# A change to a kernel

A Trainium2 kernel in Tile. Each change is traced through the code before it is run; then its result is given, and at the end why.

## The inputs

The reference program's inputs, by name, type and shape:

~~~text
x: float32 [16, 128, 1024]
ctx_4096: float32 [16, 128, 1024]
mask_SxS2_bk0: bool [128, 128]
L0_xattn_w_q: float32 [1024, 1024]
L0_xattn_w_k: float32 [256, 1024]
L0_xattn_w_v: float32 [256, 1024]
L0_xattn_w_out: float32 [1024, 1024]
L0_ffn_w12: float32 [2048, 1024]
L0_ffn_b12: float32 [2048]
L0_ffn_w3: float32 [1024, 1024]
L0_ffn_b3: float32 [1024]
~~~

## The kernel

This version passes the check below. Parts that the changes do not touch are left out, as marked.

~~~python
import itertools
from collections import deque
from contextlib import ExitStack
import concourse.bass as bass
import concourse.tile as tile
from concourse import mybir
from concourse.bass import ds, ts
from concourse.masks import make_identity
from concourse._compat import with_exitstack
F32 = mybir.dt.float32
U8 = mybir.dt.uint8
AF = mybir.ActivationFunctionType
ALU = mybir.AluOpType
AX = mybir.AxisListType
ENGINES = mybir.EngineType
PSUM = bass.MemoryType.PSUM
P = 128
D = 1024
KC = D // P
HC = KC // 2
B = 16
S = 128
G = 8
GH = 2
GL = 4
HPG = 4
DH = 32
KV = G * DH
NT = B // 2
# ... lines 30 to 42 left out
RIGHT = [
# ... lines 44 to 60 left out
NBLOCK, NPROD, LEAD = 8, 26, 10
class Stream:
    def __init__(self):
        self.work, self.debt = deque(), 0.0
    def add(self, *gens):
        self.work.extend(gens)
    def run(self, cost):
        self.debt += cost
        while self.work and self.debt > 0:
            gen = self.work[0]
            try:
                self.debt -= next(gen)
            except StopIteration:
                self.work.remove(gen)
        if not self.work:
            self.debt = 0.0
# ... lines 77 to 82 stand in the diff
        self.give(credit)
    def give(self, n):
        self.credit += n
        while self.work and self.work[0][0] <= self.credit:
            cost, fn = self.work.popleft()
            self.credit -= cost
            fn()
    def finish(self):
        self.give(100)
@with_exitstack
def xattn_ffn_kernel(
    ctx: ExitStack,
    tc: tile.TileContext,
    x: bass.AP,
    xT: bass.AP,
    ctxT: bass.AP,
    mask: bass.AP,
    wkv: bass.AP,
    wq: bass.AP,
    wq_rows: bass.AP,
    wo: bass.AP,
# ... lines 104 to 108 left out
):
    nc = tc.nc
    ctx.enter_context(tc.manual_schedule(engines={ENGINES.PE}))
# ... lines 112 to 116 left out
    def unit(shape, name):
        return units.tile([P, *shape], F32, tag="unit", name=name)
    def temp(shape, name):
        return temps.tile([P, *shape], F32, tag="tmp", name=name)
    def bank(name):
        return psum.tile([P, 512], F32, tag="ps", name=name)
# ... lines 123 to 126 left out
    keep = const.tile([P, S], U8, tag="keep", name="keep")
    drop = const.tile([P, S], F32, tag="drop", name="drop")
    b12_sb = const.tile([P, 2 * KC], F32, tag="b12", name="b12_sb")
    nc.scalar.preload_act_table_set("natural_log_exp_and_others")
    def load(src, shape, name, eng=nc.sync):
        t = unit(shape, name)
        eng.dma_start(t, src)
        return t
    def chain(ps, pairs, cost=0.87, start=True, stop=True):
        for i, (lhsT, rhs) in enumerate(pairs):
            nc.tensor.matmul(
                ps, lhsT, rhs, start=start and i == 0, stop=stop and i == len(pairs) - 1,
                skip_group_check=True,
            )
            yield cost
    def mean_var(xt, dst, name):
        st = small.tile([P, 2, nc.vector.BN_STATS_DIM], F32, tag="st", name=f"st_{name}")
        for h in range(2):
            nc.vector.bn_stats(st[:, h, :], xt[:, ts(h, 512)])
        mv = small.tile([P, 2], F32, tag="mv", name=f"mv_{name}")
        nc.vector.bn_aggr(mv, st)
        nc.vector.tensor_copy(dst, mv)
    def inv_std(mr, name):
        n = mr.shape[2]
        v, t = (small.tile([P, NT], F32, tag=f"inv_std{i}", name=f"is{i}_{name}", bufs=2)[:, :n] for i in range(2))
        y = mr[:, 1, :]
        nc.gpsimd.tensor_scalar(v, y, EPS, None, ALU.add)
        nc.scalar.activation(t, v, AF.Ln)
        nc.scalar.activation(y, t, AF.Exp, scale=-0.5)
        nc.gpsimd.tensor_mul(t, y, y)
        nc.gpsimd.tensor_mul(t, t, v)
        nc.gpsimd.tensor_scalar(t, t, -0.5, 1.5, ALU.mult, ALU.add)
        nc.gpsimd.tensor_mul(y, y, t)
    def seven_right(block, name, late):
        R, raw = {}, {}
        def blk(h, c):
            def fn():
                raw[h, c] = [block(2 * h + e, c) for e in range(2)]
                if (h, c) != (0, 1):
                    R[{(0, 0): 1, (1, 0): 2, (1, 1): 3}[h, c]] = raw[h, c]
            return 2, fn
        def diff(i, a, b, eng, out=None):
            def fn():
                t = out() if out else [unit([2, 512], f"{name}_T{i}_{e}") for e in range(2)]
                for e in range(2):
                    eng.tensor_sub(t[e], a()[e], b()[e])
                R[i] = t
            return (0 if out else 2), fn
        return R, [
            blk(0, 0), blk(0, 1),
            diff(5, lambda: raw[0, 1], lambda: raw[0, 0], nc.vector), blk(1, 1),
            diff(6, lambda: raw[1, 1], lambda: R[5], nc.vector), blk(1, 0),
            diff(7, lambda: raw[1, 1], lambda: raw[0, 1], late, out=lambda: raw[0, 1]),
            diff(4, lambda: raw[1, 0], lambda: R[6], late),
        ]
    def left_sums(*operands):
        made = []
        for ((A11, A12), (A21, A22)), name in operands:
            Sm = [unit([2, HC, P], f"{name}_S{i}") for i in range(2)]
            n = HC // len(A11)
            S1, S2, S3, S4 = ([Sm[i // 2][:, i % 2, ts(e, n)] for e in range(HC // n)] for i in range(4))
            made.append({1: A11, 2: A12, 3: S4, 4: A22, 5: S1, 6: S2, 7: S3, "A21": A21})
        for op, out, a, b in (("+", 5, "A21", 4), ("-", 6, 5, 1), ("-", 7, 1, "A21"), ("-", 3, 2, 6)):
            for A in made:
                for e in range(len(A[out])):
                    put(nc.gpsimd, A[out][e], A[a][e], op, A[b][e])
        return made
    def product(A, R, i):
        chunks = [piece[:, c, :] for piece in A[i] for c in range(piece.shape[1])]
        return [(chunk, R[i][c // 2][:, c % 2, :]) for c, chunk in enumerate(chunks)]
    def seven(A, R, name, done, hook=lambda j: None, order=(1, 5, 6, 2, 7, 3, 4)):
        banks = {}
        parted = order[1] == 2
        for j, i in enumerate(order):
            k = {2: 2 if parted else 1, 3: 5, 4: 7}.get(i, i)
            if i == k:
                banks[k] = bank(f"{name}_b{k}")
            yield from chain(banks[k], product(A, R, i), start=i == k, stop=parted and i == 1 or i not in (1, 5, 7))
            if i == 1:
                p1 = temp([512], f"{name}_p1")
                nc.scalar.copy(p1, banks[1])
            if i == 6:
                u1 = temp([512], f"{name}_u1")
                nc.vector.tensor_add(u1, banks[6], p1)
                u3 = temp([512], f"{name}_u3")
                nc.vector.tensor_add(u3, banks[5], u1)
            if i == 2:
                done((0, 0), p1 if parted else None, banks[k])
            if i == 7:
                done((1, 1), u3, banks[7])
            if i == 3:
                done((0, 1), u1, banks[5])
            if i == 4:
                done((1, 0), u1, banks[7])
            hook(j + 1)
    def put(eng, out, a, op, b):
        (eng.tensor_add if op == "+" else eng.tensor_sub)(out, a, b)
    class Right:
        def __init__(self, block, name):
            self.v, self.block, self.name = {}, block, name
            self.order = []
            for r in (r for _, r, _, _ in PRODUCTS):
                self.need(r)
        def need(self, r):
            if r in self.order:
                return
            if r >= NBLOCK:
                a, _, b = RIGHT[r - NBLOCK]
                self.need(a)
                self.need(b)
            self.order.append(r)
        def advance(self, count):
            for r in self.order[len(self.v) : max(count, 0)]:
# ... lines 240 to 243 left out
                self.v[r] = unit([2, 512], f"{self.name}_R{r}")
                put(nc.vector, self.v[r], self.v[a], op, self.v[b])
    class Left:
        def __init__(self, blocks, name):
            self.v, self.name = list(blocks), name
        def advance(self, due):
            while (i := len(self.v) - 16) < len(LEFT) and LEFT_DUE[i] <= due:
                if i % 4 == 0:
                    self.group = unit([4, 2, P], f"{self.name}_L{i // 4}")
                a, op, b = LEFT[i]
                t = self.group[:, i % 4]
                put(nc.vector, t, self.v[a], op, self.v[b])
                self.v.append(t)
    def bilinear(A, R, name, hook, direct):
        sign = {n: -1 if n in NEGATIVE else 1 for _, _, _, n in PRODUCTS if n is not None}
        left = {n: len(TERMS.get(n, ())) + (n in sign) for n in {*sign, *TERMS}}
        banks, have = {}, {}
        def term(n, t, s, psum=False, own=False):
# ... lines 262 to 268 left out
            (a, sa, keep), b, sb = have.pop(n), t, s
            out = a if keep else temp([512], f"{name}_n{n}")
            if sa == sb:
                nc.vector.tensor_add(out, b, a)
            elif sa > 0:
# ... lines 274 to 277 left out
            if left[n] == 0:
                value(n, *have.pop(n)[:2])
# ... lines 280 to 284 left out
        def evict(n, ps):
            if n in TERMS and (n in have or n < NBLOCK):
                term(n, ps, sign[n], psum=True)
                return
            t = temp([512], f"{name}_c{n}")
            nc.scalar.copy(t, ps)
            if n in TERMS:
                term(n, t, sign[n], own=True)
            else:
                value(n, t, sign[n])
        for i, (l, r, k, n) in enumerate(PRODUCTS):
            start = k not in banks
            if start:
                banks[k] = bank(f"{name}_b{k}")
            stop = not any(k == p[2] for p in PRODUCTS[i + 1 :])
            yield from chain(banks[k], [(A.v[l][:, c, :], R.v[r][:, c, :]) for c in range(2)], start=start, stop=stop)
            if n is not None and (n in TERMS or any(n == m for t in TERMS.values() for m, _ in t)):
                evict(n, banks[k])
# ... lines 303 to 309 stand in the diff
    def tick():
        for item in list(later):
            item[0] -= 1
            if item[0] <= 0:
                later.remove(item)
                stream.work.appendleft(item[1])
    def load_xs(t):
        xs[t] = load(x[t], [D], f"xs_{t}")
    def stats(t):
        mean_var(xs.pop(t), mr[t // NT][:, :, t % NT], f"a{t}")
    def turn_V(T, c, r, t):
        pt = bank(f"vt_{T}_{c}_{r}").rearrange("p (t k) -> p t k", t=4)
        for i in range(4):
            nc.tensor.transpose(pt[:, i, :], t[:, ts(i, S)], ident)
            yield 0.17
        if (T, c) not in V:
            V[T, c] = unit([4, KV], f"V_{T}_{c}")
        nc.scalar.copy(V[T, c][:, :, ts(r, P)], pt)
    def key_home(T, c, r):
# ... lines 329 to 338 stand in the diff
    def centre(i):
        ws, rows = raw_q[i], rows_in.pop(i)
        total = small.tile([P, 4], F32, tag="wm_sum", name=f"wm_sum_{i}", bufs=2)
        spread = temp([HC, P], f"wm_{i}")
        for r in range(4):
            nc.scalar.activation(rows[r], rows[r], AF.Identity, accum_out=total[:, r : r + 1])
            nc.scalar.activation(spread[:, r], ident, AF.Identity, scale=total[:, r : r + 1])
        yield 0.0
        ps = bank(f"wm_{i}").rearrange("p (r f) -> p r f", r=HC)
        nc.tensor.matmul(ps, mean_of, spread, start=True, stop=True)
# ... lines 349 to 408 stand in the diff
        T, (c, i) = t // NT, divmod(t % NT, 4)
        toks, rstd = ts(i, S), mr[T][:, 1, t % NT : t % NT + 1]
        ps = [bank(f"s_{t}_{gh}_{gl}").rearrange("p (h k) -> p h k", h=HPG) for gl in range(GL)]
        for j in range(HPG):
# ... lines 413 to 419 stand in the diff
        for two in range(2):
            nmax = small.tile([P, 2, HPG], F32, tag="nmax", name=f"nmax_{t}_{gh}_{two}")
            for e in range(2):
                s = ps[2 * two + e]
                nc.vector.scalar_tensor_tensor(
                    s, s, rstd, drop.unsqueeze(1).to_broadcast([P, HPG, S]), ALU.mult, ALU.add,
                )
                nc.vector.tensor_reduce(nmax[:, e], s, AX.X, ALU.max, negate=True)
            total = small.tile([P, 2, HPG], F32, tag="sum", name=f"sum_{t}_{gh}_{two}")
            for e in range(2):
                gl = 2 * two + e
                p = temp([HPG, S], f"p_{t}_{gh}_{gl}")
                for j in range(HPG):
                    nc.scalar.activation(
                        p[:, j, :], ps[gl][:, j, :], AF.Exp, bias=nmax[:, e, j : j + 1],
                        accum_out=total[:, e, j : j + 1],
                    )
                numbers.append(p)
            inv = small.tile([P, 2, HPG], F32, tag="inv", name=f"inv_{t}_{gh}_{two}")
            nc.vector.reciprocal(inv, total)
            for e in range(2):
                p = numbers[2 * two + e]
                nc.gpsimd.tensor_mul(p, p, inv[:, e].unsqueeze(2).to_broadcast([P, HPG, S]))
        return numbers
    def flip(bt, gh, gl, p):
        pt = bank(f"pt_{bt}_{gh}_{gl}").rearrange("p (h k) -> p h k", h=HPG)
        for j in range(HPG):
            nc.tensor.transpose(pt[:, j, :], p[:, j, :], ident)
        pT = temp([HPG, S], f"pT_{bt}_{gh}_{gl}")
        nc.vector.tensor_copy(pT, pt)
        return pT
    def values(t, gh, pTs):
        T, (c, i) = t // NT, divmod(t % NT, 4)
        if gh == 0:
            OT[t] = unit([KC, S], f"OT_{t}")
        o = bank(f"o_{t}_{gh}").rearrange("p (h k) -> p h k", h=HPG)
        for gl in range(GL):
            nc.tensor.matmul(
                o[ds(gl * DH, DH), :, :], V[T, c][:, i, ts(gh * GL + gl, DH)], pTs[gl],
                start=True, stop=True,
            )
        nc.scalar.copy(OT[t][:, ts(gh, HPG), :], o)
        if gh == GH - 1 and t < B - 2:
            spilled[t] = tc.dram_tile([P, KC, S], F32, name=f"OT_dram_{t}")
            nc.sync.dma_start(spilled[t], OT.pop(t))
    x1_dram, xn_dram, xnT = {}, {}, {}
    def load_pair(r):
        for t in (2 * r, 2 * r + 1):
            if t in spilled:
# ... lines 469 to 474 stand in the diff
    def into(xp):
        def done(rc, s, ps):
            part = xp[rc[0]][:, ts(rc[1], 512)]
            if s is not None:
                nc.gpsimd.tensor_add(part, part, s)
# ... lines 480 to 491 stand in the diff
                next(after["norm"])
            if r == B // 2 - 1:
                follow(-1, j)
        yield from seven(left_in.pop(r), wo_R, f"O{r}", into(xp), hook)
        after[r] = xp
    after, last = {}, {}
    def settle(*rs, on=None):
        n = 2 * len(rs)
        xs = [xp for r in rs for xp in after.pop(r)]
        mf = small.tile([P, 3, 4], F32, tag="mrf", name=f"mr_f{rs[0]}", bufs=4)[:, :, :n]
        for i in range(n):
            mean_var(xs[i], mf[:, :2, i], f"f{rs[0]}_{i}")
            yield
        inv_std(mf, f"f{rs[0]}")
        if on is nc.scalar:
            nc.vector.scalar_tensor_tensor(mf[:, 2, :], mf[:, 0, :], -1.0, mf[:, 1, :], ALU.mult, ALU.mult)
        for i in range(n):
            t = 2 * rs[0] + i
            xn = unit([D], f"xn_{t}")
            mean, rstd, shift = (mf[:, e, i : i + 1] for e in range(3))
            if on is nc.scalar:
# ... lines 513 to 515 left out
            xn_dram[t] = tc.dram_tile([P, D], F32, name=f"xn_dram_{t}")
            nc.sync.dma_start(xn_dram[t], xn)
            if t >= NT:
                nc.vector.tensor_add(xs[i], xs[i], last["b3"])
            x1_dram[t] = tc.dram_tile([P, D], F32, name=f"x1_dram_{t}")
            nc.sync.dma_start(x1_dram[t], xs[i])
            yield
    xn_in = {}
    def load_xn(t):
        xn_in[t] = load(xn_dram[t], [D], f"xnr_{t}")
    def turn(t):
        col, j = divmod(t, 4)
        if j == 0:
            for q in range(4):
                xnT[q, col] = unit([2, 512], f"xnT_{q}_{col}")
        xn = xn_in.pop(t)
        for h in range(2):
            pt = bank(f"xt_{t}_{h}").rearrange("p (c k) -> p c k", c=HC)
            for c in range(HC):
                nc.tensor.transpose(pt[:, c, :], xn[:, ts(h * HC + c, P)], ident)
                yield 0.17
            for i in range(2):
# ... lines 538 to 549 stand in the diff
        load_c(nc.sync, 0, 0, slice(0, 1))
        load_w(nc.scalar, 0, 0)
        load_c(nc.scalar, 0, 0, slice(1, 2))
        load_w(nc.sync, 1, 0)
        load_c(nc.sync, 1, 0)
        load_w(nc.sync, 2, 0)
        load_c(nc.scalar, 2, 0)
        load_w(nc.sync, 3, 0)
        load_c(nc.scalar, 3, 0)
        for q in range(4):
            load_w(nc.sync, q, 1)
        for q, c in ((0, 1), (1, 1), (2, 1), (3, 1)):
            load_c(nc.sync if q % 2 else nc.scalar, q, c)
        nc.sync.dma_start(b12_sb, b12)
        nc.sync.dma_start(keep, mask)
    warm = bank("warm")
    for _ in range(6):
        nc.tensor.matmul(warm[:, :P], mean_of, mean_of, start=True, stop=True)
    raw_q[0] = [load(wq[0, q], [4, 2, P], f"wq_0_{q}") for q in range(4)]
    load_rows(0)
    def loader(src, name):
        return lambda q, c: load(src[q, c], [2, 512], f"{name}_{q}_{c}")
    ctx_R, ctx_work = zip(*(
# ... lines 573 to 618 stand in the diff
            for g in list(live):
                for _ in range(n):
                    try:
                        yield next(g)
                    except StopIteration:
# ... lines 624 to 647 stand in the diff
            stream.run(share * 0.15)
            pTs = []
            for gl in range(GL):
                if pending is not None:
                    pTs.append(flip(*pending[:2], gl, pending[2][gl]))
                stream.run(share * 0.15)
            if pending is not None:
                ready = (*pending[:2], pTs)
            pending = (t, gh, p)
        if T == 0:
            stream.finish()
    stream.run(3.0)
    values(*ready)
    stream.run(5.0)
    pTs = []
    for gl in range(GL):
        pTs.append(flip(*pending[:2], gl, pending[2][gl]))
        stream.run(2.5)
    stream.finish()
    values(*pending[:2], pTs)
    plan = {}
    def at(n, j, fn, *args):
        plan.setdefault((max(n, -1), j if n >= -1 else 1), []).append((fn, args))
    def follow(n, j):
# ... lines 672 to 679 stand in the diff
    X, XI = {}, {}
    def outer_right(i, h, c):
        B11, B12, B21, B22 = (xnT.get((2 * K + h, 2 * C + c)) for K in range(2) for C in range(2))
        x = X.setdefault(i, {})
        if i == 5:
            x[h, c] = B11
            nc.vector.tensor_sub(B11, B12, B11)
        elif i == 6:
            x[h, c] = unit([2, 512], f"X6_{h}_{c}")
            nc.vector.tensor_sub(x[h, c], B22, X[5][h, c])
        elif i == 7:
            x[h, c] = B12
            nc.vector.tensor_sub(B12, B22, B12)
        elif i == 4:
            x[h, c] = B21
            nc.vector.tensor_sub(B21, B21, X[6][h, c])
        else:
            x[h, c] = {1: B11, 2: B21, 3: B22}[i]
    def inner_right(i, k):
        x, r = X[i], XI.setdefault(i, {})
# ... lines 700 to 702 left out
        a, b = {5: (x[0, 1], x[0, 0]), 6: (x[1, 1], r.get(5)), 7: (x[1, 1], x[0, 1]), 4: (x[1, 0], r.get(6))}[k]
        r[k] = x[0, 1] if k == 7 and i in (7, 4) else unit([2, 512], f"X{i}_T{k}")
        nc.vector.tensor_sub(r[k], a, b)
    quarter, outer, inner, S_dram = {}, {}, {}, {}
    def load_quarter(g, R, K):
        quarter[g, R, K] = load(w12[g, R, K], [2, 2, 2, P], f"w_{g}_{R}{K}")
    def outer_sum(g, i):
        w = {(R, K): quarter.get((g, R, K)) for R in range(2) for K in range(2)}
        out, x, op, y = {
            5: (w[1, 1], w[1, 0], "+", w[1, 1]), 6: (w[0, 0], outer.get((g, 5)), "-", w[0, 0]),
            3: (outer.get((g, 6)), w[0, 1], "-", outer.get((g, 6))), 7: (w[1, 0], w[0, 0], "-", w[1, 0]),
        }[i]
        put(nc.vector if i == 5 else nc.gpsimd, out, x, op, y)
        outer[g, i] = out
    def keep_sum(g, i):
        S_dram[g, i] = tc.dram_tile([P, 2, 2, 2, P], F32, name=f"S{i}_dram_{g}")
        nc.sync.dma_start(S_dram[g, i], outer[g, i])
    def load_sum(g, i):
        outer[g, i] = load(S_dram[g, i], [2, 2, 2, P], f"S{i}r_{g}")
    def inner_left(g, i, k):
# ... lines 723 to 725 left out
        A11, A12, A21, A22 = (s[:, h, r] for r in range(2) for h in range(2))
        if k == 1:
            inner[g, i] = {1: [A11], 2: [A12], 4: [A22], "unit": unit([4, 2, P], f"L{i}_{g}")}
            return
        A = inner[g, i]
        op, a, b, e = {
            5: ("+", A21, A22, 0), 6: ("-", None, A11, 1), 7: ("-", A11, A21, 2), 3: ("-", A12, None, 3),
        }[k]
        out = A["unit"][:, e]
        a, b = (A[5][0], b) if k == 6 else (a, A[6][0]) if k == 3 else (a, b)
        put(nc.gpsimd, out, a, op, b)
        A[k] = [out]
    results, sums_dram = {}, {}
    def hold(g, i):
        results[g, i] = [unit([2, 512], f"M{i}_{g}_{r}") for r in range(2)]
    def store(g, i, s):
        sums_dram[g, s] = [tc.dram_tile([P, 2, 512], F32, name=f"{s}{r}_dram_{g}") for r in range(2)]
        for r in range(2):
            nc.sync.dma_start(sums_dram[g, s][r], results[g, i][r])
    def fetch(g, s):
        results[g, s.lower()] = [load(sums_dram[g, s][r], [2, 512], f"{s}r_{g}_{r}") for r in range(2)]
    def gather(g, to, frm):
        for r in range(2):
            out, x = ((sums_dram if k in ("U", "V") else results)[g, k][r] for k in (to, frm))
            nc.gpsimd.dma_start(out, x, accum_op=ALU.add)
    def gates(g, k, R, C):
        x = results[g, k]
        m = 2 * g + R
        nc.scalar.activation(x[0], x[0], AF.Silu, bias=b12_sb[:, m : m + 1])
    def gated(g, k, R, C):
        x = results[g, k]
        m = 2 * g + R
        nc.vector.scalar_tensor_tensor(x[1], x[1], b12_sb[:, KC + m : KC + m + 1], x[0], ALU.add, ALU.mult)
        for c in range(2):
            nc.sync.dma_start(hT_dram[2 * C + c][m], x[1][:, c])
    def step(n):
        g, i = STEPS[n]
        def done(rc, s, ps):
            dst, u, v = (results[g, k][rc[0]][:, rc[1]] if (g, k) in results else None for k in (i, "u", "v"))
            if dst is None:
                nc.vector.tensor_add(u, u, ps)
                if s is not None:
                    nc.vector.tensor_add(u, u, s)
                return
            if s is None:
                nc.scalar.copy(dst, ps)
            else:
                nc.vector.tensor_add(dst, s, ps)
            if i == 5:
                nc.vector.tensor_add(v, v, ps if s is None else dst)
        yield from seven(
            inner.pop((g, i)), {k: [t] for k, t in XI[i].items()}, f"F{n}", done, lambda j: follow(n, j), INNER
        )
    def finish(n, *args, late=1):
        at(n, late, gates, *args)
        at(n, late + 2, gated, *args)
    for n, (g, i) in enumerate(STEPS):
        if i in (1, 2, 4):
            at(n - 2, 2, load_quarter, g, i // 2 // 2, (i + 1) // 3)
        elif i != 3:
            at(n - 2, 2, load_sum, g, i)
        for e, k in enumerate((1, 5, 6, 7, 3)):
            at(n - 1, 3 + e, inner_left, g, i, k)
        if i == 1:
            for e, (R, K) in enumerate(((1, 0), (1, 1), (0, 0))):
                at(n + 1, 4 + e, load_quarter, g, R, K)
# ... lines 792 to 821 left out
    def made(i, blocks, sums):
        for (n, j), hc in zip(blocks, ((0, 0), (0, 1), (1, 1), (1, 0))):
# ... lines 824 to 836 left out
    made(4, [quiet(n, 1)[0] for n in range(11, 15)], sums(*(quiet(n, 1)[0] for n in range(19, 23))))
    A, x1_in = {}, {}
# ... lines 839 to 847 left out
        A[k] = Left([raw[q][:, :, ts(i, P)] for i in range(4) for q in range(4)], f"A{k}")
# ... lines 849 to 855 left out
    def summed(k):
# ... lines 857 to 862 left out
        def hook(i):
            if k >= 2 and i < 4:
                add_b3(k, i)
            follow(N + (26 * k + i) // 7, (26 * k + i) % 7 + 1)
            if k == 0:
                w3_R.advance(i + 22)
            A[k].advance(i + LEAD)
            if k < 3:
                if i == 22:
                    load_x1(k + 1)
                if i == 15:
                    load_left(k + 1)
                if i > 15:
                    A[k + 1].advance(i + LEAD - NPROD)
# ... lines 877 to 890 left out
    for t, when in zip(range(8, B), ((-1, 5), (-1, 6), (0, 3), (0, 6), (1, 3), (1, 6), (2, 3), (2, 6))):
# ... lines 892 to 896 left out
        for _ in range(2 if i < 8 else 0):
# ... lines 898 to 913 left out
    with tc.manual_schedule(engines={ENGINES.PE, ENGINES.DVE, ENGINES.Activation, ENGINES.Pool, ENGINES.SP}):
# ... lines 915 to 927 left out
def kernel(**inputs):
# ... lines 929 to 932 left out
    wq, wo = a["L0_xattn_w_q"], a["L0_xattn_w_out"]
    wq = wq.reshape(GH, GL, HPG, DH, D).transpose(0, 2, 1, 3, 4).reshape(D, D)
    wo = wo.reshape(D, GH, GL, HPG, DH).transpose(0, 1, 3, 2, 4).reshape(D, D)
    wkv = np.concatenate([a["L0_xattn_w_k"], a["L0_xattn_w_v"]], axis=0)
    w12 = a["L0_ffn_w12"].reshape(2, 4, 2, P, 2, 2, 2, P).transpose(1, 2, 4, 7, 5, 0, 6, 3)
    xT, ctxT = (
# ... lines 939 to 955 left out
    arrays, args = {}, []
    for name, v in ins.items():
        v = np.ascontiguousarray(v)
        arrays[f"in_{name}_dram"] = v
        args.append(
            nc.dram_tensor(f"in_{name}_dram", v.shape, mybir.dt.from_np(v.dtype), kind="ExternalInput").ap()
        )
    args.append(nc.dram_tensor("out_0_dram", (B, S, D), F32, kind="ExternalOutput").ap())
# ... lines 964 to 967 left out
~~~

## The check

Each version is built for the chip and then run in the instruction-level simulator with its race detector on. The run must end, and the outputs must be finite and agree with the reference within bounds. A version can fail by a data race, a semaphore race, a deadlock, NaN or inf, wrong values, a read of memory that it has not written, or a refusal by the build. The simulator fills memory that was never written with NaN and refuses most reads of bytes that still belong to an earlier tile. Tile gives a tile its slot at its first write; tiles of one tag take their slots in the order in which the code first writes them, while other ready work may be reordered; a deadlock over slots is found when the kernel is built.

## Change 1, to the kernel above

~~~diff
--- before.py
+++ after.py
@@ -77,6 +77,11 @@
     def finish(self):
         while self.work:
             self.run(1e9)
+class Pieces:
+    def __init__(self, made):
+        self.made = made
+    def __getitem__(self, k):
+        return [self.made[k]]
 class Feed:
     def __init__(self, work, credit):
         self.work, self.credit = deque(work), 0
@@ -303,7 +308,6 @@
             hook(i)
     KT, V, QT = {}, {}, {}
     mr = [const.tile([P, 2, NT], F32, tag=f"mr{T}", name=f"mr_{T}") for T in range(2)]
-    wq_dram = [tc.dram_tile([P, 2, KC, P], F32, name=f"wq_dram_{m}") for m in range(4)]
     later, xs = [], {}
     def soon(n, gen):
         later.append([n, gen])
@@ -329,10 +333,6 @@
         if (T, c) not in KT:
             KT[T, c] = unit([GH, 512], f"K_{T}_{c}")
         return KT[T, c][:, r, :]
-    def query_home(T, c, m):
-        if (T, c, m // 2) not in QT:
-            QT[T, c, m // 2] = unit([2, 512], f"Q_{T}_{c}_{m // 2}")
-        return QT[T, c, m // 2][:, m % 2, :]
     rows_in = {}
     def load_rows(i):
         rows_in[i] = [load(wq_rows[4 * i + r], [D], f"wqr_{i}_{r}") for r in range(4)]
@@ -349,60 +349,209 @@
         for q in range(4):
             for c in range(2):
                 nc.vector.scalar_tensor_tensor(ws[q][:, :, c], ws[q][:, :, c], QSCALE, ps, ALU.mult, ALU.subtract)
+        yield 0.87
+    qplan = {}
+    def q_at(n, j, fn, *args):
+        qplan.setdefault((n, j), []).append((fn, args))
+    def q_follow(n, j):
+        for fn, args in qplan.pop((n, j), ()):
+            fn(*args)
+    OUTER = (1, 2, 3, 6, 5, 7, 4)
+    INNER = (1, 5, 6, 7, 2, 3, 4)
+    Q_STEPS = [(g, i) for i in OUTER for g in range(2)]
+    xq, Y, YI = {}, {}, {}
+    def load_xq(K, C, h, c):
+        xq[2 * K + h, 2 * C + c] = load(xT[C][2 * K + h, c], [2, 512], f"xq_{2 * K + h}_{2 * C + c}")
+    def q_outer_right(i, h, c):
+        B11, B12, B21, B22 = (xq.get((2 * K + h, 2 * C + c)) for K in range(2) for C in range(2))
+        y = Y.setdefault(i, {})
+        if i in (1, 2, 3):
+            y[h, c] = {1: B11, 2: B21, 3: B22}[i]
+            return
+        out, x, z = {
+            5: (B11, B12, B11), 6: (None, B22, Y.get(5, {}).get((h, c))), 7: (B12, B22, B12),
+            4: (B21, B21, Y.get(6, {}).get((h, c))),
+        }[i]
+        y[h, c] = out if out is not None else unit([2, 512], f"Y6_{h}_{c}")
+        nc.vector.tensor_sub(y[h, c], x, z)
+    def q_inner_right(i, k):
+        y, r = Y[i], YI.setdefault(i, {})
+        for e, hc in ((1, (0, 0)), (2, (1, 0)), (3, (1, 1))):
+            r.setdefault(e, y[hc])
+        a, b = {5: (y[0, 1], y[0, 0]), 6: (y[1, 1], r.get(5)), 7: (y[1, 1], y[0, 1]), 4: (y[1, 0], r.get(6))}[k]
+        r[k] = y[0, 1] if k == 7 and i in (7, 4) else unit([2, 512], f"Y{i}_T{k}")
+        nc.vector.tensor_sub(r[k], a, b)
+    q_left, q_inner, q_dram = {}, {}, {}
+    def q_part(g, R, K):
+        return [raw_q[g][2 * K + h][:, ts(R, 2)] for h in range(2)]
+    def q_outer_left(g):
+        A11, A12, A21, A22 = (q_part(g, R, K) for R in range(2) for K in range(2))
+        S = {k: unit([2, 2, 2, P], f"QS{k}_{g}") for k in (5, 6, 7, 3)}
+        for k, a, op, b in (
+            (5, A21, "+", A22), (6, S[5], "-", A11), (3, A12, "-", S[6]), (7, A11, "-", A21),
+        ):
             for h in range(2):
-                nc.sync.dma_start(wq_dram[2 * i + h][:, :, ts(q, 2), :], ws[q][:, ts(h, 2)])
-        yield 0.87
+                x, z = (t[:, h] if t in (S[5], S[6]) else t[h] for t in (a, b))
+                put(nc.gpsimd, S[k][:, h], x, op, z)
+        for k in (2, 3, 6, 5, 7, 4):
+            t = q_dram[g, k] = tc.dram_tile([P, 2, 2, 2, P], F32, name=f"QS{k}_dram_{g}")
+            if k in S:
+                nc.sync.dma_start(t, S[k])
+            else:
+                for h in range(2):
+                    nc.sync.dma_start(t[:, h], {2: A12, 4: A22}[k][h])
+    def q_load_left(g, i):
+        t = load(q_dram[g, i], [2, 2, 2, P], f"QL_{g}_{i}")
+        q_left[g, i] = [t[:, h] for h in range(2)]
+    def q_inner_left(g, i, k):
+        if i == 1:
+            q_left[g, i] = q_part(g, 0, 0)
+        A11, A12, A21, A22 = (q_left[g, i][h][:, r] for r in range(2) for h in range(2))
+        if k == 1:
+            q_inner[g, i] = {1: [A11], 2: [A12], 4: [A22], "unit": unit([4, 2, P], f"QI{i}_{g}")}
+            return
+        A = q_inner[g, i]
+        op, a, b, e = {
+            5: ("+", A21, A22, 0), 6: ("-", None, A11, 1), 7: ("-", A11, A21, 2), 3: ("-", A12, None, 3),
+        }[k]
+        a, b = (A[5][0], b) if k == 6 else (a, A[6][0]) if k == 3 else (a, b)
+        A[k] = [A["unit"][:, e]]
+        put(nc.gpsimd, A[k][0], a, op, b)
+    q_sum, q_sum_dram, q_out = {}, {}, {}
+    def q_hold(g, i):
+        q_sum[g, i] = [unit([2, 512], f"QM{i}_{g}_{r}") for r in range(2)]
+    def q_store(g, i, to):
+        q_sum_dram[g, to] = [tc.dram_tile([P, 2, 512], F32, name=f"Q{to}{r}_dram_{g}") for r in range(2)]
+        for r in range(2):
+            nc.sync.dma_start(q_sum_dram[g, to][r], q_sum[g, i][r])
+    def q_fetch(g, frm):
+        q_sum[g, frm.lower()] = [load(q_sum_dram[g, frm][r], [2, 512], f"Q{frm}r_{g}_{r}") for r in range(2)]
+    def q_gather(g, to, frm):
+        for r in range(2):
+            o, x = ((q_sum_dram if k in ("U", "V") else q_sum)[g, k][r] for k in (to, frm))
+            nc.gpsimd.dma_start(o, x, accum_op=ALU.add)
+    def q_final(g, k, R, T):
+        for r in range(2):
+            m = 4 * g + 2 * R + r
+            t = q_out[T, m] = tc.dram_tile([P, 2, 512], F32, name=f"Q_dram_{T}_{m}")
+            nc.sync.dma_start(t, q_sum[g, k][r])
+    def q_home(T, m):
+        QT[T, m] = load(q_out[T, m], [2, 512], f"Q_{T}_{m}")
+    def q_stay(g, k, R):
+        for r in range(2):
+            QT[0, 4 * g + 2 * R + r] = q_sum[g, k][r]
+    def q_step(n):
+        g, i = Q_STEPS[n]
+        def done(rc, s, ps):
+            dst, u, v = (q_sum[g, k][rc[0]][:, rc[1]] if (g, k) in q_sum else None for k in (i, "u", "v"))
+            if dst is None:
+                nc.vector.tensor_add(u, u, ps)
+                if s is not None:
+                    nc.vector.tensor_add(u, u, s)
+                return
+            if s is None:
+                nc.scalar.copy(dst, ps)
+            else:
+                nc.vector.tensor_add(dst, s, ps)
+            if i == 5:
+                nc.vector.tensor_add(v, v, ps if s is None else dst)
+        def hook(j):
+            tick()
+            q_follow(n, j)
+        yield from seven(
+            q_inner.pop((g, i)), Pieces(YI[i]), f"Q{n}", done, hook, INNER
+        )
+    def q_stats(t):
+        stats(t)
+        if t % NT == NT - 1:
+            inv_std(mr[t // NT], f"a{t // NT}")
+    def q_plans():
+        for n, (g, i) in enumerate(Q_STEPS):
+            if i != 1:
+                q_at(n - 2, 3, q_load_left, g, i)
+            for e, k in enumerate((1, 5, 6, 7, 3)):
+                q_at(n - 1, 3 + e if n else min(5 + e // 2, 7), q_inner_left, g, i, k)
+            if i in (1, 2, 3, 5):
+                q_at(n - 1, 6 if n else 7, q_hold, g, i)
+            if i == 1:
+                q_at(0 if g else -1, 7, q_outer_left, g)
+                q_at(n + 1, 2, q_store, g, i, "U")
+            if i == 2:
+                q_at(n + 1, 2, q_gather, g, 2, "U")
+                q_at(n + 2, 3, q_final, g, 2, 0, 0)
+            if i == 3:
+                q_at(n + 1, 2, q_store, g, i, "V")
+            if i == 6:
+                q_at(n - 2, 4, q_fetch, g, "U")
+                q_at(n + 1, 2, q_gather, g, "V", "u")
+            if i == 5:
+                q_at(n - 1, 6, q_fetch, g, "V")
+                q_at(n + 1, 2, q_final, g, "v", 0, 1)
+            if i == 7:
+                q_at(n + 1, 2, q_gather, g, 5, "u")
+                q_at(n + 2, 7, q_final, g, 5, 1, 1)
+            if i == 4:
+                q_at(n, 7, q_stay, g, "u", 1)
+        for e, (K, C) in enumerate(((0, 0), (1, 0), (1, 1), (0, 1))):
+            for f, (h, c) in enumerate(((0, 0), (0, 1), (1, 1), (1, 0))):
+                when = ((-1, 3 + (f + 1) // 2), (0, 1 + f), (0, 5 + f // 2), (1, 2 + f))[e]
+                q_at(*when, load_xq, K, C, h, c)
+        for i, hcs, ks in (
+            (1, [(-1, 5)] * 4, ((-1, 6), (-1, 6), (-1, 7), (0, 1))),
+            (2, [(0, 6)] * 4, ((0, 7), (1, 1), (1, 2), (1, 7))),
+            (5, [(2, 1), (2, 2), (3, 1), (3, 2)], ((6, 7), (7, 1), (7, 2), (7, 7))),
+            (3, [(2, 6)] * 4, ((2, 7), (3, 4), (3, 7), (4, 4))),
+            (6, [(4, 1), (4, 2), (4, 7), (5, 1)], ((5, 2), (5, 7), (6, 1), (6, 2))),
+            (7, [(8, 1), (8, 2), (8, 7), (9, 1)], ((9, 2), (9, 7), (10, 1), (10, 2))),
+            (4, [(10, 7), (11, 1), (11, 2), (11, 4)], ((11, 7), (12, 1), (12, 2), (12, 4))),
+        ):
+            for when, hc in zip(hcs, ((0, 0), (0, 1), (1, 1), (1, 0))):
+                q_at(*when, q_outer_right, i, *hc)
+            for when, k in zip(ks, (5, 6, 7, 4)):
+                q_at(*when, q_inner_right, i, k)
+        for t in range(NT):
+            q_at(t + 2, 1, load_xs, t)
+            q_at(t + 3, 4, q_stats, t)
+        for m in (0, 1, 4, 5):
+            q_at(12, 1 + m, q_home, 0, m)
+        for j in range(1, 8):
+            q_at(11, j, feed_ctx)
+            q_at(12, j, feed_ctx)
+            q_at(13, j, feed_ctx)
+    def feed_ctx():
+        if "ctx_1" not in feeds:
+            feeds["ctx_1"] = Feed(ctx_work[1], 0)
+        feeds["ctx_1"].give(1)
     left7, raw7, raw_q = {}, {}, {}
-    def load_left7(T, k):
-        if k < 2:
-            raw7[T, 0] = raw7[T, 1] = [load(wkv[q], [4, 2, P], f"wkv_{T}_{q}") for q in range(4)]
-        elif T == 1:
-            raw7[T, k] = [load(wq_dram[k - 2][:, i], [KC, P], f"wq_1_{k}_{i}") for i in range(2)]
-        else:
-            raw7[T, k] = raw_q[(k - 2) // 2]
+    def load_left7(T):
+        raw7[T] = [load(wkv[q], [4, 2, P], f"wkv_{T}_{q}") for q in range(4)]
     def sums_left7(T, *ks):
         operands = []
         for k in ks:
-            t = raw7.pop((T, k))
-            if T == 1 and k >= 2:
-                As = [[[t[r][:, ts(h, HC)]] for h in range(2)] for r in range(2)]
-            else:
-                blk = lambda r: 2 * r + k if k < 2 else 2 * (k % 2) + r
-                As = [[[t[2 * h + e][:, blk(r)] for e in range(2)] for h in range(2)] for r in range(2)]
+            As = [[[raw7[T][2 * h + e][:, 2 * r + k] for e in range(2)] for h in range(2)] for r in range(2)]
             operands.append((As, f"A7_{T}_{k}"))
         for k, A in zip(ks, left_sums(*operands)):
             left7[T, k] = A
     def seven_round(T, k, R):
         def done(rc, s, ps):
             r, c = rc
-            if k == 1:
-                dst = temp([512], f"vT_{T}_{c}_{r}")
-            else:
-                dst = key_home(T, c, r) if k == 0 else query_home(T, c, 2 * (k - 2) + r)
+            dst = temp([512], f"vT_{T}_{c}_{r}") if k else key_home(T, c, r)
             if s is None:
                 nc.scalar.copy(dst, ps)
             else:
                 nc.vector.tensor_add(dst, s, ps)
-            if k == 1:
+            if k:
                 soon(3, turn_V(T, c, r, dst))
         def hook(j):
             tick()
-            if 1 <= k < 5 or (T, k) == (1, 0):
-                if j == 2 and k + 1 >= 2:
-                    load_left7(T, k + 1)
-                if j == 4 and (T, k) != (0, 1):
-                    sums_left7(T, k + 1)
-            first = 0 if T else 2
-            if first <= k < first + 4:
-                t = NT * T + 2 * (k - first)
-                if j in (1, 3):
-                    load_xs(t + j // 2)
-                if j in (4, 6):
-                    stats(t + j // 2 - 2)
-                if k == first + 3 and j == 7:
-                    inv_std(mr[T], f"a{T}")
+            if (T, k, j) == (1, 0, 4):
+                sums_left7(1, 1)
+            if T == 1 and j in (1, 3):
+                load_xs(NT + 2 * k + j // 2)
+            if T == 1 and j in (4, 6):
+                q_stats(NT + 2 * k + j // 2 - 2)
             transition(T, k, j)
-        order = (1, 2, 5, 6, 7, 3, 4) if T == 0 and k < 2 else (1, 5, 6, 2, 7, 3, 4)
+        order = (1, 5, 6, 2, 7, 3, 4) if T else (1, 2, 5, 6, 7, 3, 4)
         yield from seven(left7.pop((T, k)), R, f"Q7_{T}_{k}", done, hook, order)
     OT, spilled = {}, {}
     def scores(t, gh):
@@ -413,7 +562,7 @@
             for gl in range(GL):
                 rows = ds(gl * DH, DH)
                 nc.tensor.matmul(
-                    ps[gl][:, j, :], QT[T, c, gh * 2 + j // 2][rows, j % 2, toks], KT[T, c][rows, gh, toks],
+                    ps[gl][:, j, :], QT[T, gh * HPG + j][rows, c, toks], KT[T, c][rows, gh, toks],
                     start=True, stop=True,
                 )
         numbers = []
@@ -469,6 +618,7 @@
                 OT[t] = load(spilled[t], [KC, S], f"OTr_{t}")
         pair_in[r] = [load(x[t], [D], f"xp_{t}") for t in (2 * r, 2 * r + 1)]
     pair_in, left_in = {}, {}
+    EARLY = 6
     def left_O(r):
         A = [OT.pop(t) for t in (2 * r, 2 * r + 1)]
         left_in[r], = left_sums(([[[A[t][:, ts(h, HC), :]] for h in range(2)] for t in range(2)], f"O{r}"))
@@ -480,12 +630,18 @@
             nc.vector.tensor_add(part, part, ps)
         return done
     def O_round(r):
-        if r + 1 < B // 2:
+        if EARLY <= r < B // 2 - 1:
             load_pair(r + 1)
         xp = pair_in.pop(r)
         def hook(j):
-            if j == 5 and r + 1 < B // 2:
+            if j == 3 and r < EARLY:
+                load_pair(r + 1)
+            if j == (6 if r < EARLY else 5) and r + 1 < B // 2:
                 left_O(r + 1)
+            if r < 2 and j in (1, 3):
+                load_xs(NT + 4 + 2 * r + j // 2)
+            if r < 2 and j in (4, 6):
+                q_stats(NT + 4 + 2 * r + j // 2 - 2)
             if r == 4 and j == 1:
                 after["norm"] = settle(0, 1)
             if r == 4 and j <= 4 or r == 5 and j in (1, 3, 5, 6):
@@ -538,12 +694,12 @@
                 nc.scalar.copy(xnT[2 * h + i, col][:, :, ts(j, P)], pt[:, ts(i, 2), :])
     stream = Stream()
     pre = {}
-    raw7[0, 0] = raw7[0, 1] = [unit([4, 2, P], f"wkv_0_{q}") for q in range(4)]
+    raw7[0] = [unit([4, 2, P], f"wkv_0_{q}") for q in range(4)]
     for c in range(2):
         for q in range(4):
             pre[q, c] = unit([2, 512], f"ctx_0_{q}_{c}")
     def load_w(eng, q, r):
-        eng.dma_start(raw7[0, 0][q][:, ts(r, 2)], wkv[q][:, ts(r, 2)])
+        eng.dma_start(raw7[0][q][:, ts(r, 2)], wkv[q][:, ts(r, 2)])
     def load_c(eng, q, c, e=slice(0, 2)):
         eng.dma_start(pre[q, c][:, e], ctxT[0, q, c][:, e])
     with tc.manual_schedule(engines={ENGINES.PE, ENGINES.SP, ENGINES.Activation}):
@@ -573,46 +729,37 @@
         seven_right((lambda q, c: pre[q, c]) if T == 0 else loader(ctxT[T], "ctx_1"), f"ctx_{T}", eng)
         for T, eng in enumerate((nc.vector, nc.gpsimd))
     ))
-    x_R, x_work = zip(*(
-        seven_right(loader(xT[T], f"xT_{T}"), f"xT_{T}", eng) for T, eng in enumerate((nc.vector, nc.gpsimd))
-    ))
     wo_R, wo_work = seven_right(loader(wo, "wo"), "wo", nc.gpsimd)
-    ctx_work[1].insert(1, (4, lambda: load_left7(1, 0)))
+    ctx_work[1].insert(1, (4, lambda: load_left7(1)))
     ctx_work[1].insert(4, (2, lambda: sums_left7(1, 0)))
     wo_work.insert(5, (4, lambda: load_pair(0)))
     wo_work.insert(6, (2, lambda: left_O(0)))
     feeds, making = {}, {}
     def transition(T, k, j):
-        if k == 1:
-            if j == (1 if T else 4):
-                feeds[T] = Feed(x_work[T], 0 if T else 2)
-            if T in feeds:
-                feeds[T].give(2)
-            if j == 7:
-                feeds[T].finish()
-        if k == 5:
-            if j == 1:
-                feeds[T] = Feed(wo_work if T else ctx_work[1], 2 if T else 8)
-            feeds[T].give(2)
-            if j == 7:
-                feeds[T].finish()
         if (T, k, j) == (0, 1, 2):
             Feed(ctx_work[0][6:], 100)
-        if T == 0 and k in (1, 2):
-            i = k - 1
-            if k == 1 and j == 7:
+        if (T, k) == (0, 1):
+            if j == 3:
+                making[0] = centre(0)
+                next(making[0])
+            if j == 4:
+                stream.work.appendleft(making[0])
+            if j == 5:
+                raw_q[1] = [load(wq[1, q], [4, 2, P], f"wq_1_{q}") for q in range(4)]
+            if j == 6:
                 load_rows(1)
-            if k == 1 and j == 7:
+            if j == 7:
                 nc.vector.tensor_scalar(drop, keep, 0.0, DROPPED, ALU.is_equal, ALU.mult)
-            if k == 1 and j == 6:
-                raw_q[1] = [load(wq[1, q], [4, 2, P], f"wq_1_{q}") for q in range(4)]
-            if j == 3:
-                making[i] = centre(i)
-                next(making[i])
-            if j == 5:
-                stream.work.appendleft(making[i])
-            if k == 1 and j == 6:
-                sums_left7(0, 2)
+                making[1] = centre(1)
+                next(making[1])
+                q_at(0, 3, lambda: stream.work.appendleft(making[1]))
+            q_follow(-1, j)
+        if (T, k) == (1, 1):
+            if j == 1:
+                feeds["wo"] = Feed(wo_work, 2)
+            feeds["wo"].give(2)
+            if j == 7:
+                feeds["wo"].finish()
     def in_turn(a, b, n):
         live = [a, b]
         while live:
@@ -624,24 +771,30 @@
                         live.remove(g)
                         break
     with tc.manual_schedule(engines={ENGINES.PE, ENGINES.DVE}):
+        q_plans()
         Feed(ctx_work[0][:6], 100)
         sums_left7(0, 0, 1)
         stream.add(in_turn(seven_round(0, 0, ctx_R[0]), seven_round(0, 1, ctx_R[0]), 1))
         stream.finish()
-    stream.add(*(seven_round(0, k, x_R[0]) for k in range(2, 6)))
-    stream.finish()
+    with tc.manual_schedule(engines={ENGINES.PE, ENGINES.DVE, ENGINES.Activation, ENGINES.Pool, ENGINES.SP}):
+        stream.add(*(q_step(n) for n in range(len(Q_STEPS))))
+        stream.finish()
+    feeds["ctx_1"].finish()
     pending = ready = None
-    EARLY = 6
     for T in range(2):
         if T == 0:
-            stream.add(*(seven_round(1, k, ctx_R[1] if k < 2 else x_R[1]) for k in range(6)))
-            share = 147.0 / NT / GH
+            stream.add(*(seven_round(1, k, ctx_R[1]) for k in range(2)))
+            stream.add(*(O_round(r) for r in range(2)))
+            share = 98.0 / NT / GH
         else:
-            stream.add(*(O_round(r) for r in range(EARLY)))
-            share = (24.1 * EARLY - 18.0) / NT / GH
+            stream.add(*(O_round(r) for r in range(2, EARLY)))
+            share = (24.1 * (EARLY - 2) - 12.0) / NT / GH
         for i in range(NT * GH):
             t, gh = T * NT + i // GH, i % GH
             p = scores(t, gh)
+            if (t, gh) in ((NT - 1, 0), (NT - 1, 1)):
+                for m in range(HPG):
+                    q_home(1, gh * HPG + m)
             stream.run(share * 0.25)
             if ready is not None:
                 values(*ready)
@@ -672,8 +825,6 @@
         for fn, args in plan.pop((n, j), ()):
             fn(*args)
     NG = 4
-    OUTER = (1, 2, 3, 6, 5, 7, 4)
-    INNER = (1, 5, 6, 7, 2, 3, 4)
     STEPS = [(g, i) for i in OUTER for g in range(NG)]
     first = {i: NG * e for e, i in enumerate(OUTER)}
     hT_dram = [tc.dram_tile([KC, P, 512], F32, name=f"hT_dram_{c}") for c in range(4)]
~~~

### Trace

1. The diff, hunk by hunk.
 - `Pieces`: wraps a dict so that `R[i]` is a one-item list.
 - `wq_dram` and `query_home` are removed; `QT` is now keyed `(T, m)`.
 - `centre` no longer stores to DRAM. The new Q machinery (`q_plans`, `q_step`, `q_*`) uses tag "unit", DRAM tiles, gpsimd accumulating DMAs and `seven` banks.
 - `load_left7`, `sums_left7` and `seven_round` are cut to k = 0, 1, with stats moved.
 - `scores`: operand `QT[T, gh * HPG + j][rows, c, toks]`.
 - `EARLY` moves up; `O_round` gets new load and stats hooks.
 - `raw7[0]` replaces `raw7[0, 0]`.
 - `transition` and the feeds are rewritten.
 - Main loop: Q steps run under full manual order; T=0 then streams two `seven_round`s and `O_round(0)`, `O_round(1)`; `q_home(1, m)` comes after the scores of t=7.
 - `OUTER` and `INNER` move up.

2. `Pieces`. `product` indexes `R[i][c // 2][:, c % 2, :]`. A Q left is one piece `[P, 2, P]`, so c is 0 or 1 and `c // 2` is 0. `YI[1]` exists by (-1,6), before `q_step(0)` evaluates `Pieces(YI[i])`. For n=12, `YI[4]` is made at (11,7), also in time. Shapes agree.

3. Centring. Is `raw_q[0]` read before it is centred? `transition` at j=3 runs `next(making[0])`; at j=4 it does `stream.work.appendleft(making[0])`. The stream takes `work[0]` next, so the matmul and the `scalar_tensor_tensor` writes are issued before hook j=5. There `q_inner_left(0,1,1)` only makes views, and k=5 adds after it. For g=1, `q_at(0, 3, ...)` pushes `making[1]`, and the first sum is at (0,4). `q_outer_left(1)` is at (0,7). Closed.

4. Q algebra. The steps are n=0,1 for i=1; 2,3 for i=2; 4,5 for i=3; 6,7 for i=6; 8,9 for i=5; 10,11 for i=7; 12,13 for i=4.
 - U = P1 is stored at (1,2). `q_gather(g, 2, "U")` at (3,2) gives P1+P2, which is `q_final(g, 2, 0, 0)`.
 - V = P3 is stored at (5,2). `u` is fetched at (4,4) and gains P6 in step 6. At (7,2) V gains u. `v` is fetched at (7,6), and step 8 adds P5, giving P1+P6+P5+P3, stored for R=0, T=1.
 - Step 10 adds P7 to u. At (11,2) QM5 gains u and is stored for R=1, T=1. Step 12 adds P4 to u, kept as `QT[0, 2..3]`.
 The left sums are S5=A21+A22, S6=S5-A11, S3=A12-S6, S7=A11-A21, and the right sign of 4 is B21-T6, so adding P4 is right.

5. In-place rights. `q_outer_right(5)` overwrites B11 from (2,1); i=1 ended with step 1. i=7 overwrites B12 at (8,1), after the T1 sums read it at (2,1) to (3,2). i=4 overwrites B21 at (10,7), after i=2 ended at step 3. Inner 7 overwrites `y[0, 1]` only for i in (7, 4), after inner 5 read it. Every load, for example K0C1 at (1,2) to (1,5), precedes its first use; for C=1 that is (2,1). Closed.

6. Operands. The accumulating DMAs go out on gpsimd, which the Trainium skill's DMA page requires for accumulate. The gpsimd sums take SBUF only. PSUM is read by vector and scalar only, one PSUM input each. Legal.

7. Space. The new live units near (0,7) and (12,7) are around forty of 4 KiB by program order, but the `units` pool size is left out, so no total can be formed.

8. `load_pair` timing. Is `spilled[0]` there when the "wo" feed reaches `load_pair(0)`? Credit is 14 at j=6 of round (1,1), about 45 cost units; share is 98/16 = 6.125, so iteration 7. `values` of iteration i is issued at i+2, so t=0,1 (i up to 3) are done in iteration 5. `load_pair(2)` in `O_round(1)` at j=3 comes near 86, iteration 14; t=5 needs values(11), issued in iteration 13. Closed.

9. Stats. T=1 rounds k=0,1 cover t=8..11; `O_round(0)` and `O_round(1)` cover 12..15, the last calling `inv_std(mr[1])`. T=0 ends at (10,4). Complete.

10. The deferred transposes. `seven_round` with k=1 writes `dst = temp(...)` and calls `soon(3, turn_V(T, c, r, dst))`. `later` is drained only by `tick()`: `item[0] -= 1`, and at 0 the generator is put on the stream. Who ticks? `seven_round`'s hook and `q_step`'s hook. `O_round`'s hook is printed whole: `load_pair`, `left_O`, `load_xs`, `q_stats`, `settle`, `next(after["norm"])`, `follow`. It has no `tick()`.

11. T=0 first. After `in_turn`, the remaining entries are counted down by `q_step(0)`'s hooks, so `V[0, c]` is completed. Closed for T=0.

12. T=1. Round (1,1) uses order (1, 5, 6, 2, 7, 3, 4), and each `done` precedes its hook.
 - Product 2, `done((0,0))`: ticks at hooks 4, 5, 6; count 0, released.
 - Product 7, `done((1,1))`: ticks at 5, 6, 7; released.
 - Product 3, `done((0,1))`: ticks at 6, 7; count stays 1.
 - Product 4, `done((1,0))`: tick at 7 only; count stays 2.
 Before the change, rounds (1,2) to (1,5) followed and ticked. Now the work after (1,1) is `O_round(0)` and `O_round(1)`, then `O_round(2)` onward. `stream.finish()` empties only `stream.work`, not `later`. `tick` is not called in the new `transition` or in the visible main loop.

13. Consequence. `turn_V` copies `V[T, c][:, :, ts(r, P)]`. `V[1, 0]` gets r=0 only and `V[1, 1]` gets r=1 only; columns 128..255 of the first and 0..127 of the second have no writer. `values(8, 1, ...)` reads `V[1, 0][:, 0, ts(4 + gl, 32)]`, columns 128 upward. `(1, 0)` is a key of `V`, so there is no KeyError; the matmul reads bytes of a recycled "unit" slot, or bytes never written. `values(12, 0, ...)` meets the same in `V[1, 1]`.

14. Could a hidden line tick? The T loop from `scores` to `stream.finish()` is printed, as are `turn_V`, `values`, `O_round` and `Stream`. The omitted lines inside the kernel before this point are declarations and `bilinear` or `Right` bodies, which run later. Nothing printed rescues the two generators.

15. `q_home(1, m)`. The DRAM tiles for T=1 come from (9,2), (10,2), (12,7) and (13,7), all before t=7. The loads follow `scores(7, gh)`, so the `QT[0]` units they succeed are finished with. Closed.

16. Weighing. The unwritten halves of `V[1, 0]` and `V[1, 1]` are certain on every schedule, because their writer is never issued. A slot deadlock at the build is only possible, since the pool size is hidden. The forecast is a refused read of memory with no writer in that tile, first at the matmul of `values(8, 1, ...)`.

Verdict before the run: it reads memory that it has not written, or goes out of bounds (chance of passing: 4 in 100).

### Result

The version read memory that it had not written, or went out of bounds.

~~~text
RuntimeError: Attempt to read data for sbuf tensor V_1_0_2109 (id: 413) accessed memory that's potentially conflicting with
  - A7_1_1_S0_1488 (line 123, id: 306)
~~~

## Trying a fix

Trace step 12 found this. `V_1_0_2109` (id 413) took a slot holding bytes of `A7_1_1_S0_1488` (id 306, line 123), and half of it has no writer. The repair keeps counting `later` after round (1,1); `O_round`'s hook, next in the stream, is where.

~~~diff
--- before.py
+++ after.py
@@ -635,4 +635,5 @@
         xp = pair_in.pop(r)
         def hook(j):
+            tick()
             if j == 3 and r < EARLY:
                 load_pair(r + 1)
~~~

The remaining counts 1 and 2 reach zero at hooks 1 and 2 of `O_round(0)`, and `stream.finish()` for T=0 issues both copies before `values(8, 0, ...)`. No new unit tile appears. Two `vT` temps now live slightly longer and two banks are added beside the round's own, as happened when query rounds followed. The risk is a hidden temp or bank limit, or a later fault in the new round order, which weighs less. Chance of passing: 83 in 100.

The patched version passed the check.

The run confirms that the two left-over transposes reach the stream in time and that no slot deadlock follows; the patched version was not run on a chip. The patch cures the fault and keeps the whole change. It gives up nothing but a countdown in every `O_round` hook, which finds `later` empty after the second one. The same line mends `V[1, 1]`. The two copies are issued within the T=0 loop, so `stream.finish()` is only their latest point.

## Why change 1 failed

The deciding rules are the code's own: a deferred generator is issued only after enough calls of `tick()`, and `stream.finish()` does not empty `later`. The check adds that most reads of bytes that still belong to an earlier tile are refused, this matmul's among them. Before the change, the `seven_round`s with k = 2 to 5 followed and kept ticking.

On a chip (not run), the code gives the same missing writes, so attention would use leftover bytes: harm, not only an objection of the checker.

The trace in hindsight. The forecast was right. Steps 12 and 13 decided it, and their counts and columns hold.

Step 8 is false for the failing version where it says "near 86, iteration 14". Two rounds cost 48.72, `O_round(0)` 24.36, three products 10.44 and two `turn_V` 1.36: 84.88, which at 6.125 per iteration falls in iteration 13. Its conclusion stands, because `values` for i = 11 is issued earlier in that iteration, at about 81.2. In the patched version the two released transposes add 1.36, so the load comes at 86.24, in iteration 14.

Step 14's account of the omitted lines is a guess and is incomplete: lines 513 to 515, also left out, lie in `settle`. Step 7's "around forty" is an estimate. The first result settles that no hidden line ticked in time and that the build found no slot deadlock. The gap in `V[1, 1]` was not reached in that run.

To carry over. When a change shortens or replaces the rounds that follow a countdown-deferred write, count the remaining ticks and find which later hook still calls the countdown; draining the work queue does not drain entries that are still counting.
